# A change to a kernel

A Trainium2 kernel in raw Bass. Each change is traced through the code before it is run; then its result is given, and at the end why.

## The inputs

The reference program's inputs, by name, type and shape:

~~~text
L0_attn_a_x: float32 [16, 256, 128]
L0_attn_a_w_in: float32 [384, 128]
L0_attn_a_b_in: float32 [384]
L0_attn_a_w_out: float32 [128, 128]
L0_attn_a_b_out: float32 [128]
L0_attn_b_W_x: float32 [128, 96]
L0_attn_b_W_dt: float32 [64, 128]
L0_attn_b_b_dt: float32 [128]
L0_attn_b_A_log: float32 [128, 16]
L0_attn_b_D: float32 [128]
L0_attn_b_W_out: float32 [128, 128]
L0_attn_b_b_out: float32 [128]
L0_ffn_gate_w: float32 [128, 8]
L0_ffn_w1: float32 [8, 128, 512]
L0_ffn_w2: float32 [8, 512, 128]
~~~

## The kernel

This version passes the check below. Parts that the changes do not touch are left out, as marked.

~~~python
from contextlib import ExitStack
import concourse.bass as bass
from concourse import mybir
P = 128
F32 = mybir.dt.float32
F32R = mybir.dt.float32r
U32 = mybir.dt.uint32
I32 = mybir.dt.int32
ALU = mybir.AluOpType
ACT = mybir.ActivationFunctionType
AX = mybir.AxisListType
LN_EPS = 1e-5
SCAN_EPS = 1e-12
class Progress:
    def __init__(self, sem, events):
        self.sem, self.events, self.told = sem, events, 0
    def at(self, event, b):
        return self.sem, b * len(self.events) + (self.events.index(event) + 1)
    def done(self, event):
        assert self.events[self.told % len(self.events)] == event, (event, self.events[self.told % len(self.events)])
        self.told += 1
        return self.sem, 1
class Runs:
    def __init__(self, sem, events):
        self.sem, self.events, self.told = sem, events, 0
        self.flat = [(r, e) for r, names in enumerate(events) for e in names]
    def at(self, event, r):
        return self.sem, self.flat.index((r, event)) + 1
    def done(self, event, r):
        assert self.flat[self.told] == (r, event), (self.flat[self.told], r, event)
        self.told += 1
        return self.sem, 1
class Parts:
    def __init__(self, *parts):
        self.parts = parts
    def of(self, event):
        return next(p for p in self.parts if event in p.events)
    def at(self, event, b):
        return self.of(event).at(event, b)
    def done(self, event):
        return self.of(event).done(event)
def moe_hybrid_kernel(nc, x, wqkT, wvT, b_qk, b_v, woT, b_o, W_x, W_dt, b_dt, A_logT, D_skip, W_out, b_out2,
                      gate_w, w1, w2, out):
    NSEQ, L, D = x.shape
    T = L // P
    H = 16
    DH = D // H
    E, _, FF = w1.shape
    FC = FF // P
    R = W_dt.shape[0]
    N = A_logT.shape[0] // D
    SCALE = float(DH) ** -0.5
    assert D == P and T == 2 and FC == 4 and E == 8 and N == 16
    HALVES = 16
    ROUNDS = H
    K = 2
    GROUPS = {1: (4, 4, 4, 4), 2: (6, 4, 3, 2, 1)}
    group_of = {ly: [(g, q) for g, n in enumerate(sizes) for q in range(n)] for ly, sizes in GROUPS.items()}
    GT = {ly: T * max(sizes) for ly, sizes in GROUPS.items()}
    GTM = max(GT.values())
    def slots_of(ly, g):
        return GROUPS[ly][g] * T * K
    def blocks_of(ly, g):
        return (slots_of(ly, g) * P - E) // P + E
    def late(b):
        return b >= LATE
    def last_of_group(ly, b):
        g, q = group_of[ly][b]
        return q == GROUPS[ly][g] - 1
    RUNS = [(1, 0), (1, 1), (1, 2), (1, 3), (2, 0), (2, 1), (2, 2), (2, 3), (2, 4)]
    NBS = [blocks_of(*run) for run in RUNS]
    FIRST = [sum(NBS[:r]) for r in range(len(RUNS))]
    NSLOTS = [slots_of(*run) for run in RUNS]
    NB = max(NBS)
    STORES = [-(-n // 4) for n in NBS]
    SEGS = sorted(set(NSLOTS))
    RING = 6
    ZEROS = 2 * -(-NB // (4 * RING))
    CHUNK = [sum(STORES[:r]) for r in range(len(RUNS))]
# ... lines 80 to 86 stand in the diff
    CHUNKS = T * N * D // 512
    x_v = x.rearrange("b (c p) d -> b p c d", p=P)
    out_v = out.rearrange("b (c p) d -> b p c d", p=P)
    ctx = ExitStack()
    with ctx:
        def sb(name, shape, dt=F32):
            return ctx.enter_context(nc.sbuf_tensor(name, shape, dt))
        def bank(name):
            return ctx.enter_context(nc.psum_tensor(name, [P, 512], F32))
        def sem(name):
            return ctx.enter_context(nc.semaphore(name))
        ident = sb("ident", [P, P])
        upto = sb("upto", [P, P])
        seg = {n: sb(f"seg{n}", [P, E, n]) for n in SEGS}
        thr = sb("thr", [P, E])
        iotab = sb("iotab", [P, NB])
        after = sb("after", [P, P])
        ones = sb("ones", [P, P])
        iota8 = sb("iota8", [P, E])
        tick = sb("tick", [P, 3])
        copy_rows = sb("copy_rows", [P, 4])
        ln_eps = sb("ln_eps", [P, 1])
        scan_eps = sb("scan_eps", [P, 1])
        wqk_s = sb("wqk_s", [P, HG, 2, P])
        wv_s = sb("wv_s", [P, P])
        bqk_s = sb("bqk_s", [P, HG, 2])
        bqk_m = sb("bqk_m", [P, HG, 2])
        bv_s = sb("bv_s", [P, P])
        wo_s = sb("wo_s", [P, P])
        bo_s = sb("bo_s", [P, P])
        wx_s = sb("wx_s", [P, R + 2 * N])
        wdt_s = sb("wdt_s", [R, P])
        bdt_s = sb("bdt_s", [P, P])
        Abc = sb("Abc", [P, N * D])
        D_s = sb("D_s", [P, P])
        wout_s = sb("wout_s", [P, P])
        bout_s = sb("bout_s", [P, P])
        gate_s = sb("gate_s", [P, E])
        X = sb("X", [P, NSEQ, T, P])
        a_st = sb("a_st", [P, T, 6])
        a_mv = sb("a_mv", [P, T, 2])
        a_lv = sb("a_lv", [P, T])
        a_rs = sb("a_rs", [P, T])
        a_xn = sb("a_xn", [P, T, P])
        a_xnT = sb("a_xnT", [P, L])
        qk = sb("qk", [P, HG, 2, L], F32R)
        v_b = sb("v_b", [P, 2, T, P])
        oTs = sb("oTs", [P, L])
        nmx_b = sb("nmx_b", [P, 2, T, H])
        Z_b = sb("Z_b", [P, 2, T, H])
        rz = sb("rz", [P, T, H])
        attsum = sb("attsum", [P, T, H])
        s_st = sb("s_st", [P, T, 6])
        s_mv = sb("s_mv", [P, T, 2])
        s_lv = sb("s_lv", [P, T])
        s_rs = sb("s_rs", [P, T])
        u_s = sb("u_s", [P, T, P])
        uT = sb("uT", [P, L])
        yTs = sb("yTs", [P, L])
        dlrT = sb("dlrT", [R, L])
        bc_b = sb("bc_b", [P, 2, T, 2 * N])
        dneg = sb("dneg", [P, T, P])
        delta = sb("delta", [P, T, P])
        du_b = sb("du_b", [P, 2, T, P])
        Rs_b = sb("Rs_b", [P, 2, T, P])
        SLOTS, REC_SLOTS = 4, 8
        rings = sb("rings", [P, SLOTS + REC_SLOTS, 4 * D])
        Pw = sb("Pw", [P, T, N * D])
        ysum = sb("ysum", [P, 4 * D])
        y_b = sb("y_b", [P, 2, T, P])
        uD_b = sb("uD_b", [P, 2, T, P])
        p_st = sb("p_st", [P, T, 6])
        p_mv = sb("p_mv", [P, T, 2])
        p_lv = sb("p_lv", [P, T])
        p_rs = sb("p_rs", [P, T])
        xnT = {1: sb("p_xnT", [P, L]), 2: sb("q_xnT", [P, L])}
        q_st = sb("q_st", [P, T, 6])
        q_mv = sb("q_mv", [P, T, 2])
        q_lv = sb("q_lv", [P, T])
        q_rs = sb("q_rs", [P, T])
        xnb, top, topi, eb, gbuf, pos, tw = ({} for _ in range(7))
        for ly in (1, 2):
            xnb[ly] = sb(f"xnb{ly}", [P, 2, GT[ly], P])
            top[ly] = sb(f"top{ly}", [P, GT[ly], 8])
            topi[ly] = sb(f"topi{ly}", [P, GT[ly], 8], U32)
            eb[ly] = sb(f"eb{ly}", [P, len(GROUPS[ly]), NB], I32)
            gbuf[ly] = sb(f"gbuf{ly}", [P, 2, T, K, P])
            pos[ly] = sb(f"pos{ly}", [P, len(GROUPS[ly]), GT[ly] * K], U32)
            tw[ly] = sb(f"tw{ly}", [P, len(GROUPS[ly]), GT[ly], K])
# ... lines 176 to 179 left out
        hot_b = sb("hot", [P, E * GTM * K])
# ... lines 181 to 218 left out
        def round_of(half, later=0):
# ... lines 220 to 265 left out
        ROUTE = ["diff", "hot", "sum", "rec", "w", "inc", "gt", "nb", "iend", "ist", "a1", "a2", "a3", "a4", "posf", "pos", "le", "cnt", "eb"]
        prep_dve, prep_act, prep_pe, route_dve, route_act, route_pe, comb_dve = ({} for _ in range(7))
        for ly in (1, 2):
            prep_dve[ly] = Parts(Progress(sem(f"prep{ly}_dve"), ["st0", "stats0", "stats1", "xn0", "xn"]),
                                 Progress(sem(f"prep{ly}_top_dve"), ["top0", "top1", "topi"]))
            prep_act[ly] = Parts(Progress(sem(f"prep{ly}_act"), ["ln", "rstd"]), Progress(sem(f"prep{ly}_xnT_act"), ["xnT"]))
            prep_pe[ly] = Progress(sem(f"prep{ly}_pe"), ["xnT", "lg"])
            route_dve[ly] = Progress(sem(f"route{ly}_dve"), ROUTE)
# ... lines 274 to 287 left out
        def rows_scattered(r):
            return s_scat[r % 2], 16 * sum(NSLOTS[r % 2:r + 1:2])
# ... lines 290 to 294 left out
        def stores_done(r, j):
            return 16 * (sum(len(range(j % 2, s, 2)) for s in STORES[:r]) + j // 2 + 1)
        def all_stored(r, parity):
            return 16 * sum(len(range(parity, s, 2)) for s in STORES[:r + 1])
# ... lines 299 to 307 left out
        def final_at(n, half, later=0):
            return [b for p, h, bs in FINAL for b in bs if (n - p) * HALVES + half - h == later]
        def prepared(n):
            early = tail_s.get(n - 1)
            return [(b, 0) for b in [early] if b is not None and not late(b)] + [(b, 3) for b in [tail_s.get(n)] if b is not None and late(b)]
        def routed(n):
            return [(ly, group_of[ly][b][0]) for ly, b in [(1, tail_a.get(n))] + [(2, b) for b, _ in prepared(n)]
                    if b is not None and last_of_group(ly, b)]
        def last_prepared(n):
            return (prepared(n) or [(None, 0)])[-1][0]
# ... lines 318 to 359 left out
        def _(sp):
# ... lines 361 to 403 left out
            def begin(r):
                ly, g = RUNS[r]
                sp.wait_ge(*route_dve[ly].at("eb", g))
# ... lines 407 to 434 left out
        def _(pool):
# ... lines 436 to 502 left out
            def scan_rest(b):
                pool.wait_ge(*scan_dve.at("u", b))
                if late(b - 2):
                    pool.wait_ge(*late_pe.at("Y7", b - 2 - LATE))
# ... lines 507 to 516 left out
            def scatter_rows(ly, g, n):
                r = RUNS.index((ly, g))
                if n == 0:
                    pool.wait_ge(*route_dve[ly].at("pos", g))
# ... lines 521 to 527 left out
            def gather_rows(ly, b, m):
                g, q = group_of[ly][b]
# ... lines 530 to 538 left out
            def phase(n):
# ... lines 540 to 544 left out
                for half in range(HALVES):
# ... lines 546 to 555 left out
                    if half == 0 and ct is not None and not late(ct):
                        scan_sum(ct, 5)
                    if half == 2 and ct is not None and not late(ct):
                        scan_sum(ct, 6)
                    if half == 4 and ct is not None and not late(ct):
                        scan_sum(ct, 7)
                        scan_skip(ct)
                    if half in (0, 2, 4) and ct is not None and late(ct):
                        late_fold(ct, 5 + half // 2)
                    if half % 2 == 0 and half >= 6 and cm is not None and late(cm):
# ... lines 566 to 568 left out
                    if half in (8, 10, 12) and cm is not None and not late(cm):
# ... lines 570 to 582 left out
        def _(act):
# ... lines 584 to 634 left out
            def scan_L(b, k):
                act.wait_ge(*scan_act.at(f"E{k}", b))
                if late(b - 1):
                    act.wait_ge(*late_pe.at(f"Y{k}", b - 1 - LATE))
# ... lines 639 to 647 left out
            def late_yT(b):
                act.wait_ge(*late_pe.at("Y7", b - LATE))
# ... lines 650 to 653 left out
            def route_exp(ly, g):
                act.wait_ge(*route_dve[ly].at("diff", g))
                n = GROUPS[ly][g] * T
# ... lines 657 to 667 left out
            def phase(n):
                a, at, c, cm, ct = (m.get(n) for m in (head, tail_a, front, middle, tail_s))
                for half in range(HALVES):
# ... lines 671 to 687 left out
                    if half == 6 and ct is not None and late(ct):
                        late_yT(ct)
                    if half == 9 and ct is not None and late(ct):
                        rstd(prep_act[2], prep_dve[2], ct, q_mv, q_lv, q_rs)
                    if at is not None and half == (10 if relaxed(at) else 8):
                        rstd(prep_act[1], prep_dve[1], at, p_mv, p_lv, p_rs)
# ... lines 694 to 701 left out
                    if half == 12 and ct is not None and not late(ct):
                        scan_yT(ct)
                    if half == 14 and ct is not None and not late(ct):
                        rstd(prep_act[2], prep_dve[2], ct, q_mv, q_lv, q_rs)
# ... lines 706 to 728 left out
        def _(dve):
# ... lines 730 to 762 left out
                                                    op1=ALU.subtract)
                last.then_inc(*attn_dve.done(f"qk{g}"))
            def attn_v(b):
                dve.wait_ge(*attn_pe.at("v", b))
                dve.tensor_tensor(v_b[:, b % 2], mp[:, 0:T * P].rearrange("p (c d) -> p c d", c=T),
                                  bv_s[:].unsqueeze(1).broadcast_to([P, T, P]), ALU.add).then_inc(*attn_dve.done("v"))
            def attn_max(b, r):
                dve.wait_ge(*attn_pe.at(f"score{r}", b))
                dve.tensor_reduce(nmx_b[:, b % 2, :, r], sc[round_bank(b, r)][:].rearrange("p (c m) -> p c m", c=T), AX.X, ALU.max,
                                  negate=True).then_inc(*attn_dve.done(f"max{r}"))
            def attn_out(b):
                dve.wait_ge(*attn_act.at(f"exp{ROUNDS - 1}", b))
                dve.reciprocal(rz[:], Z_b[:, b % 2]).then_inc(*attn_dve.done("rz"))
                dve.wait_ge(*attn_dve.at("rz", b))
                dve.tensor_tensor(attsum[:], Z_b[:, b % 2], rz[:], ALU.mult).then_inc(*attn_dve.done("attsum"))
                dve.wait_ge(*attn_dve.at("attsum", b))
                v = v_b[:, b % 2].rearrange("p c (h d) -> p (c h) d", d=DH)
                dve.tensor_tensor(v, v,
                                  attsum[:].rearrange("p c h -> p (c h)").unsqueeze(2).broadcast_to([P, T * H, DH]),
                                  ALU.mult).then_inc(*attn_dve.done("o"))
            def attn_add(b):
                dve.wait_ge(*attn_pe.at("out", b))
                dve.wait_ge(*attn_pool.at("xb", b))
                dve.tensor_tensor(X[:, b], mp[:, 0:T * P].rearrange("p (c d) -> p c d", c=T), X[:, b],
                                  ALU.add).then_inc(*attn_dve.done("x1"))
            def scan_stats(b):
                dve.wait_ge(*comb_dve[1].at("x", b))
                stats(scan_dve, b, s_st, s_mv)
            def scan_norm(b):
                normalise(scan_dve, scan_act, b, s_mv, s_rs, u_s, ("u0", "u"))
            def scan_dpre(b):
                dve.wait_ge(*scan_pe.at("dpre", b))
                dve.tensor_tensor(delta[:], ma[:, 0:T * P].rearrange("p (c d) -> p c d", c=T),
                                  bdt_s[:].unsqueeze(1).broadcast_to([P, T, P]), ALU.add).then_inc(*scan_dve.done("dpre"))
                dve.wait_ge(*scan_dve.at("dpre", b))
                dve.scalar_tensor_tensor(out=dneg[:], in0=delta[:], scalar=-1.0, in1=delta[:], op0=ALU.mult,
                                         op1=ALU.min).then_inc(*scan_dve.done("dneg"))
            def scan_delta(b):
                dve.wait_ge(*scan_act.at("log", b))
                dve.scalar_tensor_tensor(out=delta[:], in0=delta[:], scalar=0.0, in1=dneg[:], op0=ALU.max,
                                         op1=ALU.add).then_inc(*scan_dve.done("delta"))
                dve.wait_ge(*scan_dve.at("delta", b))
                wait_latest(dve, (scan_dve, f"P{CHUNKS - 1}", b - 2))
                dve.tensor_tensor(du_b[:, b % 2], delta[:], u_s[:], ALU.mult).then_inc(*scan_dve.done("du"))
            def scan_inputs(b, k):
                c, _, states = quarter(k)
                bc, du = bc_b[:, b % 2], du_b[:, b % 2]
                dve.wait_ge(*scan_act.at(f"L{k}", b))
                if k == 0:
                    dve.wait_ge(*scan_dve.at("du", b))
                if c == 0:
                    wait_latest(dve, (scan_pe, f"S{k + CHUNKS // T}", b - 1))
                for n in states:
                    e = exp_slot(k)[:, (n % 4) * D:(n % 4 + 1) * D]
                    last = dve.scalar_tensor_tensor(out=Pw[:, c, n * D:(n + 1) * D], in0=e, scalar=bc[:, c, n:n + 1], in1=du[:, c, :], op0=ALU.mult, op1=ALU.mult)
                last.then_inc(*scan_dve.done(f"P{k}"))
            def scan_weigh(b, k):
                c, _, states = quarter(k)
                bc = bc_b[:, b % 2]
                dve.wait_ge(*scan_pe.at(f"S{k}", b))
                dve.wait_ge(*scan_act.at(f"r{k}", b))
                for n in states:
                    s = slice((n % 4) * D, (n % 4 + 1) * D)
                    last = dve.scalar_tensor_tensor(out=rec_slot(k)[:, s], in0=sc[2 + k % 2][:, s], scalar=bc[:, c, N + n:N + n + 1],
                                                    in1=rec_slot(k)[:, s], op0=ALU.mult, op1=ALU.mult)
                last.then_inc(*scan_dve.done(f"X{k}"))
            def scan_add(b):
                dve.wait_ge(*(late_pe.at("out", b - LATE) if late(b) else scan_pe.at("out", b)))
                dve.wait_ge(*scan_pool.at("xb", b))
                o = late_bank[b % 2][:, L:L + T * P] if late(b) else ma[:, 0:T * P]
                dve.tensor_tensor(X[:, b], o.rearrange("p (c d) -> p c d", c=T), X[:, b],
                                  ALU.add).then_inc(*scan_dve.done("x3"))
            def prep_stats(ly, b):
                dve.wait_ge(*(attn_dve.at("x1", b) if ly == 1 else scan_dve.at("x3", b)))
                stats(prep_dve[ly], b, *((p_st, p_mv) if ly == 1 else (q_st, q_mv)))
            def prep_norm(ly, b):
                g, q = group_of[ly][b]
                if q == 0 and g >= 2:
                    dve.wait_ge(*rows_scattered(RUNS.index((ly, g - 2))))
                normalise(prep_dve[ly], prep_act[ly], b, *((p_mv, p_rs) if ly == 1 else (q_mv, q_rs)), xnb[ly][:, g % 2, q * T:(q + 1) * T], ("xn0", "xn"))
            def prep_top(ly, b):
                pr, q = prep_dve[ly], group_of[ly][b][1]
                dve.wait_ge(*prep_pe[ly].at("lg", b))
                dve.memset(tick[:, 1:2], 0.0)
                for c in range(T):
                    dve.max(top[ly][:, q * T + c, :], mp[:, L + c * E:L + (c + 1) * E]).then_inc(*pr.done(f"top{c}"))
                dve.wait_ge(*pr.at("top1", b))
                dve.memset(tick[:, 2:3], 0.0)
                for c in range(T):
                    last = dve.max_index(topi[ly][:, q * T + c, :], top[ly][:, q * T + c, :], mp[:, L + c * E:L + (c + 1) * E])
                last.then_inc(*pr.done("topi"))
            def route_hot(ly, g):
                ro = route_dve[ly]
                dve.wait_ge(*prep_dve[ly].at("topi", sum(GROUPS[ly][:g + 1]) - 1))
                n = GROUPS[ly][g] * T
                dve.tensor_tensor(tdiff[:, 0:n], top[ly][:, 0:n, 0:K], top[ly][:, 0:n, 0:1].broadcast_to([P, n, K]),
                                  ALU.subtract).then_inc(*ro.done("diff"))
                dve.tensor_tensor(by_expert(hot_b, ly, g).rearrange("p e (c k) -> p e c k", k=K),
                                  topi[ly][:, 0:n, 0:K].unsqueeze(1).broadcast_to([P, E, n, K]),
                                  iota8[:].unsqueeze(2).unsqueeze(3).broadcast_to([P, E, n, K]), ALU.is_equal).then_inc(*ro.done("hot"))
            def route_weights(ly, g):
                ro = route_dve[ly]
                dve.wait_ge(*route_act[ly].at("texp", g))
                n = GROUPS[ly][g] * T
                dve.tensor_reduce(tsum[:, 0:n], texp[:, 0:n], AX.X, ALU.add).then_inc(*ro.done("sum"))
                dve.wait_ge(*ro.at("sum", g))
                dve.reciprocal(trec[:, 0:n], tsum[:, 0:n]).then_inc(*ro.done("rec"))
                dve.wait_ge(*ro.at("rec", g))
                dve.tensor_tensor(tw[ly][:, g, 0:n], texp[:, 0:n], trec[:, 0:n].unsqueeze(2).broadcast_to([P, n, K]),
                                  ALU.mult).then_inc(*ro.done("w"))
            def route_slots(ly, g):
                ro = route_dve[ly]
                w = slots_of(ly, g)
                n = E * w
                pre, tot = (mp[:, o:o + n].rearrange("p (e j) -> p e j", e=E) for o in (0, n))
                inc, rk = by_expert(inc_b, ly, g), by_expert(rk_b, ly, g)
                dve.wait_ge(*route_pe[ly].at("cnt", g))
                dve.tensor_tensor_scan(inc_b[:, 0:n], seg[w][:].rearrange("p e j -> p (e j)"), mp[:, n:2 * n],
                                       0.0, ALU.mult, ALU.add).then_inc(*ro.done("inc"))
                dve.wait_ge(*ro.at("inc", g))
                dve.tensor_tensor(gt[:], inc[:, :, w - 1:w].broadcast_to([P, E, E]), thr[:].unsqueeze(1).broadcast_to([P, E, E]),
                                  ALU.is_gt).then_inc(*ro.done("gt"))
                dve.wait_ge(*ro.at("gt", g))
                dve.tensor_reduce(nb[:], gt[:], AX.X, ALU.add).then_inc(*ro.done("nb"))
                dve.wait_ge(*ro.at("nb", g))
                dve.tensor_tensor_scan(iend[:], ones[:, 0:E], nb[:], 0.0, ALU.mult, ALU.add).then_inc(*ro.done("iend"))
                dve.wait_ge(*ro.at("iend", g))
                dve.tensor_tensor(ist[:], iend[:], nb[:], ALU.subtract).then_inc(*ro.done("ist"))
                dve.tensor_tensor(rk, tot, inc, ALU.subtract).then_inc(*ro.done("a1"))
                dve.wait_ge(*ro.at("a1", g))
                dve.tensor_tensor(rk, pre, rk, ALU.subtract).then_inc(*ro.done("a2"))
                dve.wait_ge(*ro.at("a2", g))
                dve.scalar_tensor_tensor(out=rk, in0=ist[:].unsqueeze(2).broadcast_to([P, E, w]), scalar=float(P), in1=rk,
                                         op0=ALU.mult, op1=ALU.add).then_inc(*ro.done("a3"))
            def route_rows(ly, g):
                ro = route_dve[ly]
                w = slots_of(ly, g)
                hot, rk = by_expert(hot_b, ly, g), by_expert(rk_b, ly, g)
                dve.wait_ge(*ro.at("a3", g))
                dve.tensor_tensor(rk, rk, hot, ALU.mult).then_inc(*ro.done("a4"))
                dve.wait_ge(*ro.at("a4", g))
                dve.tensor_reduce(posf[:, 0:w], rk.rearrange("p e j -> p j e"), AX.X, ALU.add).then_inc(*ro.done("posf"))
                dve.wait_ge(*ro.at("posf", g))
                dve.tensor_scalar(pos[ly][:, g, 0:w], posf[:, 0:w], -1.0, None, ALU.add).then_inc(*ro.done("pos"))
                dve.tensor_tensor(le[:], iend[:].unsqueeze(1).broadcast_to([P, NB, E]), iotab[:].unsqueeze(2).broadcast_to([P, NB, E]),
                                  ALU.is_le).then_inc(*ro.done("le"))
                dve.wait_ge(*ro.at("le", g))
                dve.tensor_reduce(cnt[:], le[:], AX.X, ALU.add).then_inc(*ro.done("cnt"))
                dve.wait_ge(*ro.at("cnt", g))
                dve.tensor_scalar(eb[ly][:, g], cnt[:], float(E - 1), None, ALU.min).then_inc(*ro.done("eb"))
            def combine(ly, b):
                cd, (g, q) = comb_dve[ly], group_of[ly][b]
                dve.wait_ge(s_g[ly, b % 2], 16 * T * K * (b // 2 + 1))
                dve.wait_ge(*(attn_dve.at("x1", b) if ly == 1 else scan_dve.at("x3", b)))
                for k in range(K):
                    if k:
                        dve.wait_ge(*cd.at("k0", b))
                    for c in range(T):
                        last = dve.scalar_tensor_tensor(out=X[:, b, c], in0=gbuf[ly][:, b % 2, c, k], scalar=tw[ly][:, g, q * T + c, k:k + 1],
                                                        in1=X[:, b, c], op0=ALU.mult, op1=ALU.add)
                    last.then_inc(*cd.done("k0" if k == 0 else "x"))
            def block_xT(r, b):
                dve.wait_ge(*run_pe.at(f"T{b}", r))
                dve.tensor_copy(xT[:, b % 2], hb[b % 2][:, 0:P]).then_inc(*run_dve.done(f"xT{b}", r))
            def block_out(r, b):
                j = b // 4
                dve.wait_ge(*run_pe.at(f"dn{b}", r))
                if b % 4 == 0 and (r or j >= 2):
                    dve.wait_ge(s_yg[j % 2], stores_done(r, j) - 16)
                o = (b % 4) * P
                dve.tensor_copy(eos[:, j % 2, o:o + P], hb[b % 2][:, 0:P]).then_inc(*run_dve.done(f"o{b}", r))
            def run_half(n, half):
                for r, j in turns(n, half):
                    for b in pair(r, j):
                        block_xT(r, b)
            def run_outs(n, half):
                for r, j in turns(n, half):
                    for b in pair(r, j - 1):
                        block_out(r, b)
            def phase(n):
                a, at, c, cm, ct = (m.get(n) for m in (head, tail_a, front, middle, tail_s))
                for half in range(HALVES):
                    if half == 0 and a == 0:
                        attn_stats(0)
                        attn_norm(0)
                    if half == 1 and c is not None:
                        combine(1, c)
                        scan_stats(c)
                    for g in qk_groups(a, half, "dve") if a is not None else []:
                        attn_qk(a, g)
                    if half == 3 and c is not None:
                        scan_norm(c)
                    if half == 5 and a is not None:
                        attn_v(a)
                    if half == 4 and at is not None:
                        attn_out(at)
                    if at is not None and half == (9 if relaxed(at) else 7):
                        attn_add(at)
                        prep_stats(1, at)
                    if half == 8 and c is not None:
                        scan_dpre(c)
                    if half == 8 and n + 1 in head:
                        attn_stats(head[n + 1])
                    if at is not None and half == (11 if relaxed(at) else 9):
                        prep_norm(1, at)
                    if half == 8 and ct is not None and late(ct):
                        scan_add(ct)
                        prep_stats(2, ct)
                    if half == 10 and ct is not None and late(ct):
                        prep_norm(2, ct)
                    for b, later in prepared(n):
                        if half == (13 if later else 9):
                            prep_top(2, b)
                    if half == 10 and c is not None:
                        scan_delta(c)
                    if half == 10 and n + 1 in head:
                        attn_norm(head[n + 1])
                    if at is not None and half == (15 if relaxed(at) else 13):
                        prep_top(1, at)
                    if half == 13 and ct is not None and not late(ct):
                        scan_add(ct)
                        prep_stats(2, ct)
                    for ly, g in routed(n):
                        if half == 13:
                            route_hot(ly, g)
                        if half == 14:
                            route_weights(ly, g)
                            route_slots(ly, g)
                        if half == 15:
                            route_rows(ly, g)
                    if half == 15 and ct is not None and not late(ct):
                        prep_norm(2, ct)
                    run_outs(n, half)
                    if half % 2 == 1 and cm is not None:
                        scan_inputs(cm, half // 2)
                    if half % 2 == 0 and half >= 4 and cm is not None:
                        scan_weigh(cm, half // 2 - 2)
                    if half in (0, 2) and ct is not None:
                        scan_weigh(ct, 6 + half // 2)
                    if a is not None and round_of(half) >= 0:
                        attn_max(a, round_of(half))
                    if at is not None and round_of(half) + HALVES in rounds:
                        attn_max(at, round_of(half) + HALVES)
                    run_half(n, half)
                    for b in final_at(n, half, 6):
                        combine(2, b)
            run(phase)
        @block.tensor
        def _(pe):
            pe.wait_ge(c_pool, CONSTS)
            pe.wait_ge(w_attn, W_ATTN)
            pe.wait_ge(c_dve, 5)
            pe.wait_ge(w_scan, W_SCAN)
            pe.wait_ge(w_gate, 16)
            def transposes(dst, src, progress, event):
                for c in range(T):
                    last = pe.transpose(dst[:, c * P:(c + 1) * P], src[:, c, :], ident[:])
                last.then_inc(*progress.done(event))
            def ma_free(n):
                if n - 1 in tail_s and not late(tail_s[n - 1]):
                    pe.wait_ge(*scan_dve.at("x3", tail_s[n - 1]))
                elif n - 1 in front:
                    pe.wait_ge(*scan_act.at("R", front[n - 1]))
                elif n - 1 in head:
                    pe.wait_ge(*attn_dve.at("qk3", head[n - 1]))
            def mp_free(n):
                b, c = tail_a.get(n - 1), last_prepared(n - 1)
                if routed(n - 1):
                    ly, g = routed(n - 1)[-1]
                    pe.wait_ge(*route_dve[ly].at("a2", g))
                elif b is not None:
                    pe.wait_ge(*prep_dve[1].at("topi", b))
                elif c is not None:
                    pe.wait_ge(*prep_dve[2].at("topi", c))
                elif n - 1 in head:
                    pe.wait_ge(*attn_dve.at("v", head[n - 1]))
            def token_products(dst, srcT, w, progress, event):
                for c in range(T):
                    last = pe.matmul(dst[:, c * P:(c + 1) * P], srcT[:, c * P:(c + 1) * P], w[:], start=True, stop=True)
                last.then_inc(*progress.done(event))
            def attn_xnT(n, b):
                ma_free(n)
                pe.wait_ge(*attn_dve.at("xn", b))
                transposes(ma, a_xn, attn_pe, "xnT")
            def attn_qk(n, b, g):
                if g == 0:
                    pe.wait_ge(*attn_act.at("xnT", b))
                elif alone(b):
                    pe.wait_ge(*attn_dve.at(f"qk{g - 1}", b))
                elif g == 1:
                    mp_free(n)
                else:
                    pe.wait_ge(*attn_dve.at(f"qk{g - 2}", b))
                for w in range(2):
                    last = pe.matmul(qk_bank(b, g)[:, w * L:(w + 1) * L], wqk_s[:, g, w, :], a_xnT[:], start=True, stop=True)
                last.then_inc(*attn_pe.done(f"qk{g}"))
            def attn_v(n, b):
                if alone(b):
                    mp_free(n)
                else:
                    pe.wait_ge(*attn_dve.at(f"qk{HG - 1}", b))
                token_products(mp, a_xnT, wv_s, attn_pe, "v")
            def attn_scores(b, rs):
                for r in rs:
                    if r % HG == 0:
                        pe.wait_ge(*attn_dve.at(f"qk{r // HG}", b))
                    if user_before(b, r):
# ... lines 1070 to 1095 left out
                transposes(ma, u_s, scan_pe, "uT")
            def scan_xdbl(b):
                pe.wait_ge(*scan_act.at("uT", b))
                pe.matmul(ma[0:R, 0:L], wx_s[:, 0:R], uT[:], start=True, stop=True)
                for c in range(T):
                    o = L + c * 2 * N
                    last = pe.matmul(ma[:, o:o + 2 * N], uT[:, c * P:(c + 1) * P], wx_s[:, R:R + 2 * N], start=True, stop=True)
                last.then_inc(*scan_pe.done("xdbl"))
            def scan_dpre(b):
                pe.wait_ge(*scan_act.at("bc", b))
                token_products(ma, dlrT, wdt_s, scan_pe, "dpre")
            def scan_R(b):
                pe.wait_ge(*scan_dve.at("delta", b))
                pe.matmul(ma[:, 0:P], after[:], delta[:, 0, :], start=True, stop=False)
                pe.matmul(ma[:, 0:P], ones[:], delta[:, 1, :], start=False, stop=True)
                pe.matmul(ma[:, P:2 * P], after[:], delta[:, 1, :], start=True, stop=True).then_inc(*scan_pe.done("R"))
            def scan_sums(b, k):
                c, s, _ = quarter(k)
                pe.wait_ge(*scan_dve.at(f"P{k}", b))
                if k >= 2:
                    pe.wait_ge(*scan_dve.at(f"X{k - 2}", b))
                elif b:
                    pe.wait_ge(*scan_dve.at(f"X{k + CHUNKS - 2}", b - 1))
                else:
                    before, last = bank_users[2 + k][-1]
                    pe.wait_ge(*attn_act.at(f"exp{last}", before))
                products = [(upto, Pw[:, c, s])]
                if c == 1:
                    products += [(ones, Pw[:, 0, s])]
                for m, (w, v) in enumerate(products):
                    last = pe.matmul(sc[2 + k % 2][:], w[:], v, start=(m == 0), stop=(m == len(products) - 1))
                last.then_inc(*scan_pe.done(f"S{k}"))
            def late_sum(b, k):
                c = k // 4
                y = late_bank[b % 2][:, c * P:(c + 1) * P]
                if k == 0:
                    if late(b - 2):
                        pe.wait_ge(*scan_dve.at("x3", b - 2))
                    else:
                        pe.wait_ge(*attn_act.at(f"exp{ROUNDS - 1}", NSEQ - 1))
                if k % 4 == 0:
                    pe.wait_ge(*scan_pool.at("uD", b))
                    pe.matmul(y, uD_b[:, b % 2, c], ident[:], start=True, stop=False)
                pe.wait_ge(*late_pool.at(f"F{k}", b - LATE))
                for n in range(2):
                    last = pe.matmul(y, rec_slot(k)[:, n * D:(n + 1) * D], ident[:], start=False, stop=(k % 4 == 3 and n == 1))
                last.then_inc(*late_pe.done(f"Y{k}"))
            def late_proj(b):
                pe.wait_ge(*late_act.at("yT", b - LATE))
                token_products(late_bank[b % 2][:, L:L + T * P], yTs, wout_s, late_pe, "out")
            def scan_yT(n, b):
                if n in front:
                    pe.wait_ge(*scan_act.at("R", front[n]))
                elif n in head:
                    pe.wait_ge(*attn_dve.at("qk2", head[n]))
                else:
                    ma_free(n)
                pe.wait_ge(*scan_pool.at("yD", b))
                transposes(ma, y_b[:, b % 2], scan_pe, "yT")
            def scan_proj(b):
                pe.wait_ge(*scan_act.at("yT", b))
                token_products(ma, yTs, wout_s, scan_pe, "out")
            def prep_xnT(n, ly, b):
                if ly == 1:
                    if prepared(n):
                        pe.wait_ge(*prep_dve[2].at("topi", prepared(n)[0][0]))
                elif len(prepared(n)) == 2 and b == prepared(n)[1][0]:
                    pe.wait_ge(*prep_dve[2].at("topi", b - 1))
                elif n in tail_a:
                    pe.wait_ge(*attn_dve.at("x1", tail_a[n]))
                else:
                    mp_free(n)
                pe.wait_ge(*prep_dve[ly].at("xn", b))
                g, q = group_of[ly][b]
                transposes(mp, xnb[ly][:, g % 2, q * T:(q + 1) * T], prep_pe[ly], "xnT")
            def prep_logits(ly, b):
                pe.wait_ge(*prep_act[ly].at("xnT", b))
                for c in range(T):
                    last = pe.matmul(mp[:, L + c * E:L + (c + 1) * E], xnT[ly][:, c * P:(c + 1) * P], gate_s[:], start=True, stop=True)
                last.then_inc(*prep_pe[ly].done("lg"))
            def route_counts(n, ly, g):
                if ly == 2 and n in tail_a:
                    pe.wait_ge(*prep_dve[1].at("topi", tail_a[n]))
                pe.wait_ge(*route_dve[ly].at("hot", g))
                w = E * slots_of(ly, g)
                h = hot_b[:, 0:w]
                pe.matmul(mp[:, 0:w], upto[:], h, start=True, stop=True)
                pe.matmul(mp[:, w:2 * w], ones[:], h, start=True, stop=True).then_inc(*route_pe[ly].done("cnt"))
            def block_T(r, b):
                if b % 4 == 0:
                    pe.wait_ge(*stage_loaded(r, b // 4))
                if b >= 2:
                    pe.wait_ge(*run_dve.at(f"o{b - 2}", r))
                elif r:
                    last = NBS[r - 1]
                    pe.wait_ge(*run_dve.at(f"o{last - 2 + (b + last) % 2}", r - 1))
                pe.transpose(hb[b % 2][:, 0:P], stage[:, stage_slot(r, b)], ident[:]).then_inc(*run_pe.done(f"T{b}", r))
            def block_up(r, b):
                n = FIRST[r] + b
                pe.wait_ge(*run_dve.at(f"xT{b}", r))
                pe.wait_ge(w_ring[n % WR], 16 * (n // WR + 1))
                for k in range(FC):
                    f = slice(k * P, (k + 1) * P)
                    last = pe.matmul(hb[b % 2][:, f], wring[:, n % WR, 0, f], xT[:, b % 2], start=True, stop=True)
                last.then_inc(*run_pe.done(f"up{b}", r))
            def block_down(r, b):
                n = FIRST[r] + b
                pe.wait_ge(*run_act.at(f"h{b}", r))
                for k in range(FC):
                    f = slice(k * P, (k + 1) * P)
                    last = pe.matmul(hb[b % 2][:, 0:P], hid[:, b % 2, f], wring[:, n % WR, 1, f], start=(k == 0), stop=(k == FC - 1))
                last.then_inc(*run_pe.done(f"dn{b}", r))
            def run_downs(n, half):
                for r, j in turns(n, half):
                    for b in pair(r, j - 1):
                        block_down(r, b)
            def run_half(n, half):
                for r, j in turns(n, half):
                    for b in pair(r, j):
                        block_T(r, b)
                for r, j in ups(n, half):
                    for b in pair(r, j):
                        block_up(r, b)
            def phase(n):
                a, at, c, cm, ct = (m.get(n) for m in (head, tail_a, front, middle, tail_s))
                for half in range(HALVES):
                    if half == 0 and a is not None:
                        attn_xnT(n, a)
                    for g in qk_groups(a, half, "pe") if a is not None else []:
                        attn_qk(n, a, g)
                    if a is not None and half == (4 if alone(a) else 5):
                        attn_v(n, a)
                    if half == 5 and c is not None:
                        scan_uT(n, c)
                    if half == 6 and at is not None:
                        attn_oT(n, at)
                    if half == 6 and c is not None:
                        scan_xdbl(c)
                    if at is not None and half == (8 if relaxed(at) else 7):
                        attn_proj(at)
                    if half == 8 and c is not None:
                        scan_dpre(c)
                    if half == 7 and ct is not None and late(ct):
                        late_proj(ct)
                    for b, later in prepared(n):
                        if half == 8 + later:
                            prep_xnT(n, 2, b)
                        if half == 9 + later:
                            prep_logits(2, b)
                    if half == 11 and c is not None:
                        scan_R(c)
                    if at is not None and half == (12 if relaxed(at) else 11):
                        prep_xnT(n, 1, at)
                    if at is not None and half == (14 if relaxed(at) else 12):
                        prep_logits(1, at)
                    if half == 12 and ct is not None and not late(ct):
                        scan_yT(n, ct)
                    if half == 13 and ct is not None and not late(ct):
                        scan_proj(ct)
                    if half == 14:
                        for ly, g in routed(n):
                            route_counts(n, ly, g)
                    run_downs(n, half)
                    if half == 1 and ct is not None:
                        scan_sums(ct, 7)
                    if half % 2 == 1 and half > 1 and cm is not None:
                        scan_sums(cm, half // 2 - 1)
                    if half in (0, 2, 4) and ct is not None and late(ct):
                        late_sum(ct, 4 + half // 2)
                    if half == 5 and ct is not None and late(ct):
                        late_sum(ct, 7)
                    if half % 2 == 0 and half >= 8 and cm is not None and late(cm):
# ... lines 1268 to 1315 left out
~~~

## The check

Each version is built for the chip and then run in the instruction-level simulator with its race detector on. The run must end, and the outputs must be finite and agree with the reference within bounds. A version can fail by a data race, a semaphore race, a deadlock, NaN or inf, wrong values, a read of memory that it has not written, or a refusal by the build. The simulator fills memory that was never written with NaN and refuses most reads of bytes that still belong to an earlier tile.

## Change 1, to the kernel above

~~~diff
--- before.py
+++ after.py
@@ -80,7 +80,7 @@
     EARLY = [RUNS.index(run) for run in ((2, 1), (2, 3), (2, 4))]
     WR = 4
     SCAN_FIRST = 9
-    LATE = 7
+    LATE = 6
     CONSTS = 6 + 2 * E + NB + 1 + 2 * len(SEGS) + 3
     HG = 4
     LOW_COPY = (2, 1)
~~~

### Trace

1. The diff has one hunk: `LATE = 7` becomes `LATE = 6`. It alters `late(b)`, so sequence 6 moves from the ordinary scan tail to the late one. The printed places touched include:
   - `late_sum`, `late_proj`, `late_yT` and the `b - LATE` indices of `late_pe`, `late_act` and `late_pool`;
   - `scan_add`'s source bank;
   - `ma_free`;
   - `prepared(n)`, and through it `routed(n)`, `prep_top`, `prep_xnT` and the tables `top[2]` and `topi[2]`.

2. Late progress indices. For b = 6, `late_pe.at("Y7", b - LATE)` has index 0, and b = 7 has index 1. The consumers use the same subtraction, and the producers' `done` takes no index: it counts posts in order, starting with the first late sequence. `scan_L` for b = 7 tests `late(6)` and waits on Y at index 0, which `late_sum(6, k)` posts. The printed indices shift together and this closes.

3. Late bank at first use. Is `late_bank[0]` free for b = 6? `late_sum(6, 0)` takes the else branch, since `late(4)` is false, and waits `attn_act.at(f"exp{ROUNDS - 1}", NSEQ - 1)`. That orders the data after the last attention exp. A cycle would need that exp to be issued behind this wait. The definitions of `middle`, `tail_a` and `late_bank` are left out, so this cannot be decided from the printed lines.

4. `scan_add(6)` now waits `late_pe.at("out", 0)` and reads `late_bank[0][:, L:L + T * P]`, which `late_proj(6)` writes. `late_sum(8, 0)` waits `scan_dve.at("x3", 6)` before reusing that bank. This closes.

5. `prepared(n)` at the crossover. It returns `(tail_s[n-1], 0)` if that sequence is not late, plus `(tail_s[n], 3)` if that one is late. The code expects consecutive sequences there, since `prep_xnT` waits `topi` of `b - 1` for the second entry.
   - Before the change, the pair was [(6, 0), (7, 3)].
   - After the change, the pair is [(5, 0), (6, 3)].

   `GROUPS[2]` is (6, 4, 3, 2, 1), so group 0 holds sequences 0 to 5 and group 1 holds 6 to 9. Sequence 5 is therefore the last of group 0, and sequence 6 has g = 1, q = 0. With the old pair, both 6 and 7 lay in group 1 with q = 0 and 1, and neither ended a group. The crossover now straddles a group boundary.

6. Is group 0 routed before sequence 6 touches its tables? `routed(n)` yields (2, 0) because `last_of_group(2, 5)` holds. The DVE order in that phase is:
   - half 9: `prep_top(2, 5)`, writing `top[2][:, 10:12]`;
   - half 13: the loop `for b, later in prepared(n)` calls `prep_top(2, 6)`;
   - still in half 13, further down: `route_hot(2, 0)`.

   `top[2]` and `topi[2]` have `GT[2]` = 12 rows and no group parity. With q = 0, `prep_top(2, 6)` writes rows 0 and 1 through `dve.max(top[ly][:, q * T + c, :], ...)` and `dve.max_index(topi[ly][:, q * T + c, :], ...)`. `route_hot(2, 0)` has n = 12 and reads rows 0 to 11 of both tables. Rows 0 and 1, which belong to sequence 0, have already been replaced by those of sequence 6.

7. Is the new write-to-read pair at least ordered? `route_hot` waits `prep_dve[2].at("topi", 5)`, since `sum(GROUPS[2][:1]) - 1` is 5. The `prep{ly}_top_dve` counter gains three per sequence, so the wait is for 18. `max_index` for sequence 6 posts 21. The next DVE instructions are the `diff` subtraction, reading `top`, and the `hot` comparison, reading `topi[ly][:, 0:n, 0:K]`. The inner wait on `top1` of sequence 6 covers `top`, but nothing covers `topi` at 21. The Trainium skill's VectorE page says the drain that follows each DVE op does not make a same-engine read-after-write safe. The kernel's own waits on `ro.at(...)` between dependent DVE instructions follow that rule. So `hot` reads `topi` rows 0 and 1 with no ordering after their last writer.

8. Bank `mp` in that phase. `route_counts` waits for `hot` of group 0 before overwriting `mp[:, 0:384]`, which includes sequence 6's logits at columns 256 to 271. That wait names an instruction issued after sequence 6's `max_index`, but it adds no order between `max_index` and `hot`. The fault in step 7 stands.

9. Weighing. The unordered `topi` access follows from program order alone on every schedule that reaches it. Even if it were ordered, sequence 0 would be routed with sequence 6's experts, giving wrong values, but outputs are compared after the race detector has seen the access. A deadlock around the late bank remains possible only through left-out lines. The forecast is a data race on `topi[2]` rows 0 and 1 between `prep_top(2, 6)` and `route_hot(2, 0)`.

Verdict before the run: it fails with a data race (chance of passing: 4 in 100).

### Result

The version failed with a data race.

~~~text
RaceCondition: Single-core race (core 0)
READ(topi2) without proper synchronization with prior op WRITE(topi2) which is DVE instruction #1727, but this READ is only synchronized with DVE instructions through #1725.
Prior Instruction I-10853 : DVE MaxIndex out=[dt.uint32@topi2_set:[[96, 128], [1, 8]]] in=[dt.float32@top2_set:[[96, 128], [1, 8]], dt.float32@prep_bank_set+256:[[512, 128], [1, 8]]] 
Current Instruction I-10857 : DVE TensorTensor out=[dt.float32@hot_set:[[192, 128], [1, 192]]] in=[dt.uint32@topi2_set:[[96, 128], [0, 8], [8, 12], [1, 2]], dt.float32@iota8_set:[[8, 128], [1, 8], [0, 12], [0, 2]]] op=AluOpType.is_equal  update:S[route2_dve]++1
~~~

## Trying a fix

Steps 6 and 7 hold. The reported prior write #1727 is sequence 6's first `MaxIndex` on `topi2`; the `is_equal` read I-10857 is group 0's `hot`, covered only through #1725. Ordering alone would leave sequence 6's experts in rows 0 and 1, so the repair gives `top` and `topi` separate rows by group parity.

~~~diff
--- before.py
+++ after.py
@@ -168,6 +168,6 @@
         for ly in (1, 2):
             xnb[ly] = sb(f"xnb{ly}", [P, 2, GT[ly], P])
-            top[ly] = sb(f"top{ly}", [P, GT[ly], 8])
-            topi[ly] = sb(f"topi{ly}", [P, GT[ly], 8], U32)
+            top[ly] = sb(f"top{ly}", [P, 2 * GT[ly], 8])
+            topi[ly] = sb(f"topi{ly}", [P, 2 * GT[ly], 8], U32)
             eb[ly] = sb(f"eb{ly}", [P, len(GROUPS[ly]), NB], I32)
             gbuf[ly] = sb(f"gbuf{ly}", [P, 2, T, K, P])
@@ -842,13 +842,14 @@
                 normalise(prep_dve[ly], prep_act[ly], b, *((p_mv, p_rs) if ly == 1 else (q_mv, q_rs)), xnb[ly][:, g % 2, q * T:(q + 1) * T], ("xn0", "xn"))
             def prep_top(ly, b):
-                pr, q = prep_dve[ly], group_of[ly][b][1]
+                pr, (g, q) = prep_dve[ly], group_of[ly][b]
+                row = g % 2 * GT[ly] + q * T
                 dve.wait_ge(*prep_pe[ly].at("lg", b))
                 dve.memset(tick[:, 1:2], 0.0)
                 for c in range(T):
-                    dve.max(top[ly][:, q * T + c, :], mp[:, L + c * E:L + (c + 1) * E]).then_inc(*pr.done(f"top{c}"))
+                    dve.max(top[ly][:, row + c, :], mp[:, L + c * E:L + (c + 1) * E]).then_inc(*pr.done(f"top{c}"))
                 dve.wait_ge(*pr.at("top1", b))
                 dve.memset(tick[:, 2:3], 0.0)
                 for c in range(T):
-                    last = dve.max_index(topi[ly][:, q * T + c, :], top[ly][:, q * T + c, :], mp[:, L + c * E:L + (c + 1) * E])
+                    last = dve.max_index(topi[ly][:, row + c, :], top[ly][:, row + c, :], mp[:, L + c * E:L + (c + 1) * E])
                 last.then_inc(*pr.done("topi"))
             def route_hot(ly, g):
@@ -856,8 +857,9 @@
                 dve.wait_ge(*prep_dve[ly].at("topi", sum(GROUPS[ly][:g + 1]) - 1))
                 n = GROUPS[ly][g] * T
-                dve.tensor_tensor(tdiff[:, 0:n], top[ly][:, 0:n, 0:K], top[ly][:, 0:n, 0:1].broadcast_to([P, n, K]),
+                row = g % 2 * GT[ly]
+                dve.tensor_tensor(tdiff[:, 0:n], top[ly][:, row:row + n, 0:K], top[ly][:, row:row + n, 0:1].broadcast_to([P, n, K]),
                                   ALU.subtract).then_inc(*ro.done("diff"))
                 dve.tensor_tensor(by_expert(hot_b, ly, g).rearrange("p e (c k) -> p e c k", k=K),
-                                  topi[ly][:, 0:n, 0:K].unsqueeze(1).broadcast_to([P, E, n, K]),
+                                  topi[ly][:, row:row + n, 0:K].unsqueeze(1).broadcast_to([P, E, n, K]),
                                   iota8[:].unsqueeze(2).unsqueeze(3).broadcast_to([P, E, n, K]), ALU.is_equal).then_inc(*ro.done("hot"))
             def route_weights(ly, g):
~~~

Sequence 6 now writes rows 12 and 13 of both tables, while group 0 reads rows 0 to 11, so both the race and the lost experts go. The four tables grow by 1280 bytes per partition together, and the total SBUF use is not printed. `route_counts` waits for `hot`, issued on the DVE after sequence 6's last logits read. The late bank's first use and left-out readers of `top` remain risks, but passing is likelier than not. Chance of passing: 76 in 100.

The patched version passed the check.

The pass confirms that parity rows remove the race and keep sequence 0's experts until group 0 has read them; it was not run on a chip. It also shows that the enlarged tables fit and that the late bank does not deadlock. The patch cures the fault and keeps `LATE = 6` and the half-13 order. It gives up 1280 bytes per partition. Layer 1's share, 512 of them, was not tested alone.

## Why change 1 failed

The deciding rule is that a table reused by the next group needs either its own rows per group or all of the old group's reads before the first new write. Waits between the two DVE instructions would order only the reported pair and would leave sequence 6's experts in rows 0 and 1.

A chip would be harmed (not run): even perfectly ordered, sequence 0's rows would hold sequence 6's experts.

In the passing kernel, `LATE = 7` paired 6 and 7 inside group 1, so rows 0 and 1 were not rewritten between group 0's last preparation and its `route_hot`.

The trace in hindsight. The forecast was right. Steps 5 to 7 decided it, and the message confirms their pair of instructions.

Step 8 left open whether the wait for `hot` is enough to protect sequence 6's logits. The patched version keeps that wait alone, with `hot` still issued after `max_index`, and the check accepts it.

The wrong values that step 9 named are absent from the patched version, because group 0's rows are no longer overwritten. Step 3 rested on left-out lines, and the patched version, which keeps `LATE = 6`, shows no deadlock there.

To carry over. When a constant moves a crossover that prepares two sequences in one phase, check whether the pair now straddles a group boundary, and whether tables without group parity are read for the old group before the new group's first rows are written.
